# A change to a kernel

A Trainium2 kernel in raw Bass. Each change is traced through the code before it is run; then its result is given, and at the end why.

## The inputs

From the reference program:

~~~python
kernel_name = 'mk_gnn_ffn_d2_gnn_r8_f6a076'
~~~

The reference program's inputs, by name, type and shape:

~~~text
x: float32 [1250, 512]
src: int32 [40000]
dst: int32 [40000]
L0_gnn_Ws: float32 [8, 512, 64]
L0_gnn_Wb: float32 [8, 64]
L0_gnn_a_w: float32 [8, 128]
L0_gnn_a_b: float32 [8]
L0_ffn_Wg: float32 [512, 16]
L0_ffn_bg: float32 [16]
L0_ffn_We: float32 [16, 512, 512]
L0_ffn_be: float32 [16, 512]
L1_gnn_W: float32 [512, 512]
L1_gnn_b: float32 [512]
L1_ffn_Wr: float32 [512, 8]
L1_ffn_br: float32 [8]
L1_ffn_W1: float32 [8, 512, 512]
L1_ffn_b1: float32 [8, 512]
L1_ffn_W2: float32 [8, 512, 512]
L1_ffn_b2: float32 [8, 512]
~~~

## The kernel

This version passes the check below. Parts that the changes do not touch are left out, as marked.

~~~python
import math
import numpy as np
import concourse.bass as bass
from concourse import mybir
from contextlib import ExitStack
F32 = mybir.dt.float32
F16 = mybir.dt.float16
I32 = mybir.dt.int32
ALU = mybir.AluOpType
ACT = mybir.ActivationFunctionType
AX = mybir.AxisListType
P = 128
NODES, D = 1250, 512
T = (NODES + P - 1) // P
NP = T * P
LAST = NODES - (T - 1) * P
K = D // P
EDGES = 40000
CH = 3
GE = CH * P
NG = (EDGES + GE - 1) // GE
GLAST = EDGES - (NG - 1) * GE
WN = 16
NW = NP // WN
RW = WN * T
NPAIR = NG + NW - 1
LB = 8
# ... lines 28 to 34 stand in the diff
S1 = 208
SPILL = E1 * S1
NO = (NODES - S1 + P - 1) // P
ROW = D + 3 + E1
FAR = 4096
WS = 256.0
RZ = 4
BY_ACT = (1, 3, 4, 5, 7, 9)
STEEP = 1e30
RX = 4
RW32 = 6
BEGIN = {1 + t: t for t in range(T)}
B_GW = max(BEGIN) + 2
B_CS = B_GW + 2
EPS = 1e-5
SLOPE = 0.2
def gnn_ffn_kernel(nc, x_d, src_d, dst_d, Ws_d, Wb_d, aw_d, ab_d, Wg_d, bg_d, We_d, be_d, gW_d, gb_d,
                   Wr_d, br_d, W1_d, b1_d, W2_d, b2_d, out_d):
    ctx = ExitStack()
    with ctx:
        def sb(name, shape, dt=F32):
            return ctx.enter_context(nc.sbuf_tensor(name, shape, dt))
        sems = {}
        def sem(name):
            if name not in sems:
                sems[name] = ctx.enter_context(nc.semaphore(name))
            return sems[name]
        def carve(region, at, shape, dt=F32):
            n = int(np.prod(shape))
            words = n if dt in (F32, I32) else (n + 1) // 2
            v = region[:, at:at + words]
            if dt != F32:
                v = v.bitcast(dt)
            if len(shape) > 1:
                names = " ".join(f"a{i}" for i in range(len(shape)))
                v = v.rearrange(f"p ({names}) -> p {names}", **{f"a{i}": s for i, s in enumerate(shape)})
            return v, at + words
        row = sb("row", [P, T, ROW])
        x = row[:, :, 0:D]
        ident = sb("ident", [P, P])
        ident16 = sb("ident16", [P, P], F16)
        tri = sb("tri", [P, P])
        ones = sb("ones", [P, P])
        zero16 = sb("zero16", [P, 400], F16)
        xh_ring = sb("xh_ring", [P, 2, D])
        xT_ring = sb("xT_ring", [P, 2, K, P])
# ... lines 81 to 100 left out
        C, o = carve(mid, 0, [T, NP], F16)
        gWT, o = carve(mid, o, [K, D])
        free0 = o
        hp, o = carve(mid, o, [T, 2, D], F16)
# ... lines 105 to 107 left out
        z0, o = carve(mid, o, [NP], F16)
        big = sb("big", [P, E1 * K * D])
        src_i, o = carve(big, 0, [GE], I32)
        dst_i, o = carve(big, o, [GE], I32)
        lo_i, o = carve(big, o, [GE], I32)
        hi_i, o = carve(big, o, [GE], I32)
        w_i, o = carve(big, o, [GE], I32)
        lo_f, o = carve(big, o, [GE])
        q_f, o = carve(big, o, [GE])
        iota_lo, o = carve(big, o, [P], F16)
# ... lines 118 to 124 stand in the diff
        from_, o = carve(big, o, [NPAIR])
        inside, o = carve(big, o, [NPAIR])
        tv, o = carve(big, o, [NPAIR])
        wneg, o = carve(big, o, [NPAIR])
        wk, o = carve(big, o, [NPAIR], I32)
        W0, o = carve(big, o, [K, H, F])
        VP, o = carve(big, 0, [T, 2, H, 2, FE], F16)
        nacc, o = carve(big, o, [T, H, FE])
        z1, o = carve(big, o, [NP], F16)
        unit = 2 * K * D
        W32 = [carve(big, i * unit, [2, K, D])[0] for i in range(3)] + \
              [carve(mid, unit // 2 + i * unit, [2, K, D])[0] for i in range(3)]
        W16 = [[carve(big, 3 * unit + l * K * D, [2, K, D], F16)[0] for l in range(2)],
               [carve(mid, 0, [2, K, D], F16)[0], carve(mid, unit // 2 + 3 * unit, [2, K, D], F16)[0]]]
        aux = sb("aux", [P, T * D])
        thr_bc, _ = carve(aux, 0, [2, NP])
        x2T, _ = carve(aux, 0, [T, K, P])
        xs, o = carve(aux, 0, [RX, 2, ROW])
        ids, o = carve(aux, o, [RX, 2], I32)
        Wb_bc, o = carve(aux, 2 * NP, [H, F])
# ... lines 145 to 147 left out
        raw1, o = carve(aux, 2 * NP, [T, 2, FE])
        junk, o = carve(aux, o, [NP], F16)
        work = sb("work", [P, 2 * T * FE + RZ * NP // 2])
        vtmp, o = carve(work, 0, [2, T, FE])
        cz, o = carve(work, o, [RZ, NP], F16)
        xT16, o = carve(work, 0, [2, 2, K, S1], F16)
# ... lines 154 to 156 left out
        W0T, _ = carve(work, 0, [2, D])
        thrT, _ = carve(work, 0, [NP])
        hs, o = carve(work, 0, [2, D])
        rtmp, o = carve(work, o, [2, D])
        gW, _ = carve(work, 1812, [K, D])
        zero, _ = carve(work, NP, [1, ROW])
        raw = [raw0, raw1]
        zmask = [z0, z1]
        at = 0
        Wa, at = carve(small, at, [K, 2 * H])
        cb, at = carve(small, at, [2 * H])
        ab_bc, at = carve(small, at, [H])
        sc, at = carve(small, at, [T, 2 * H])
        atb, at = carve(small, at, [T, H])
        thr, at = carve(small, at, [T, H])
        asmax, at = carve(small, at, [H])
        cs, at = carve(small, at, [H])
        zz, at = carve(small, at, [T, H])
        ll, at = carve(small, at, [T, H])
        e1t, at = carve(small, at, [T, H])
        e2t, at = carve(small, at, [T, H])
        d1t, at = carve(small, at, [T, H])
        A1, at = carve(small, at, [T, H])
        A2, at = carve(small, at, [T, H])
        B1, at = carve(small, at, [T, H])
        B2, at = carve(small, at, [T, H])
        steep, at = carve(small, at, [T, H])
        grp, at = carve(small, at, [8])
        kt, at = carve(small, at, [MAXPASS])
        npass, at = carve(small, at, [1], I32)
        rden, at = carve(small, at, [H])
        msum, at = carve(small, at, [T, K])
        mean, at = carve(small, at, [K])
        gt, at = carve(small, at, [4, E0])
        gs, at = carve(small, at, [8])
        gidx, at = carve(small, at, [1], I32)
        at = 0
        lg, at = carve(small, at, [T, E1])
        mx10, at = carve(small, at, [T])
        em, at = carve(small, at, [T])
        oh, at = carve(small, at, [T, E1])
        osum, at = carve(small, at, [T, E1])
        eq, at = carve(small, at, [T, E1])
        rank, at = carve(small, at, [T])
        first, at = carve(small, at, [T])
        over, at = carve(small, at, [T])
        pos, at = carve(small, at, [T], I32)
        cmp_, at = carve(small, at, [E1, NO])
        tl, at = carve(small, at, [E1])
        cum, at = carve(small, at, [E1])
        base, at = carve(small, at, [E1])
        tcmp, at = carve(small, at, [NO, E1 - 1])
        te_f, at = carve(small, at, [NO])
        te, at = carve(small, at, [NO], I32)
        nspill, at = carve(small, at, [1], I32)
        b1o, at = carve(small, at, [K])
        gsum, at = carve(small, at, [RX, 2])
        gate, at = carve(small, at, [RX, 2])
        gate_ws, at = carve(small, at, [RX, 2])
# ... lines 216 to 218 left out
        bank = [ctx.enter_context(nc.psum_tensor(f"bank{i}", [P, 512], F32)) for i in range(8)]
        thr_d = nc.dram_tensor("thr_scratch", [H, NP], F32, kind="Internal").ap()
# ... lines 221 to 223 left out
        block = ctx.enter_context(nc.Block())
        def at_least(eng, name, value):
            if isinstance(value, int) and value <= 0:
                return
# ... lines 228 to 233 stand in the diff
        def _(sp):
            sp.wait_ge(sem("edge_pads"), 2)
            full = (NG - 1) * GE
            for i_d, i_sb in ((src_d, src_i), (dst_d, dst_i)):
                sp.dma_start(i_sb[0:NG - 1, :], i_d[0:full].rearrange("(g e) -> g e", e=GE)).then_inc(sem("ld_edges"), 16)
                sp.dma_start(i_sb[NG - 1:NG, 0:GLAST], i_d[full:EDGES].rearrange("(g e) -> g e", g=1)).then_inc(sem("ld_edges"), 16)
            for k in range(K):
                sp.dma_start(W0[:, k, :, :], Ws_d[:, k * P:(k + 1) * P, :].rearrange("h p f -> p h f")).then_inc(sem("ld_w0"), 16)
# ... lines 242 to 249 left out
            sp.dma_start(gW, gW_d.rearrange("(k p) i -> p k i", p=P)).then_inc(sem("ld_gw"), 16)
            for dst, src in ((gb_bc[:, :], gb_d.partition_broadcast(P)),
# ... lines 252 to 256 left out
                sp.dma_start(dst, src).then_inc(sem("ld_w1"), 16)
# ... lines 258 to 269 left out
            sp.dma_start(We, We_d[bass.ds(e, 1), :, :].rearrange("a (k p) o -> p (a k) o", p=P)).then_inc(sem("ld_we"), 16)
            sp.dma_start(be_bc[:, :], be_d[bass.ds(e, 1), :].rearrange("a o -> (a o)").partition_broadcast(P)).then_inc(sem("ld_we"), 16)
# ... lines 272 to 304 left out
            sp.sem_inc(sem("o_done"), 1)
            with sp.If(n > 0):
                sp.wait_ge(sem("o_scattered"), 16 * T)
                with sp.Fori(0, n) as i:
                    sp.wait_ge(sem("o_done"), i + 1)
                    sp.sem_inc(sem("sp_step"), 1)
                    e = sp.value_load(te[0:1, bass.ds(i, 1)], min_val=0, max_val=E1 - 1)
                    sp.dma_start(W32[0][:, 0, :, :], W1_d[bass.ds(e, 1), :, :].rearrange("a (k p) f -> p (a k) f", p=P)).then_inc(sem("o_ld"), 16)
                    sp.dma_start(W32[0][:, 1, :, :], W2_d[bass.ds(e, 1), :, :].rearrange("a (k p) f -> p (a k) f", p=P)).then_inc(sem("o_ld"), 16)
                    sp.dma_start(gb_bc[:, :], b2_d[bass.ds(e, 1), :].rearrange("a o -> (a o)").partition_broadcast(P)).then_inc(sem("o_ld"), 16)
                    sp.dma_start(xs[:, 0, 0, :], xp_d[bass.ds(i * P + SPILL, P), :]).then_inc(sem("o_ld"), 16)
                sp.wait_ge(sem("o_done"), n + 1)
                sp.sem_inc(sem("sp_step"), 1)
        @block.gpsimd
        def _(g):
            nc.gpsimd.memset(src_i[96:NG, :], 0).then_inc(sem("edge_pads"), 1)
            nc.gpsimd.memset(dst_i[96:NG, :], NP).then_inc(sem("edge_pads"), 1)
# ... lines 322 to 325 left out
            nc.gpsimd.memset(ident[:, :], 0.0).then_inc(sem("pc"), 1)
            g.wait_ge(sem("pc"), 2)
            nc.gpsimd.affine_select(out=tri[:, :], in_=ones[:, :], compare_op=ALU.is_gt, fill=0.0,
                                    base=0, pattern=[[1, P]], channel_multiplier=-1)
            nc.gpsimd.affine_select(out=ident[:, :], in_=ident[:, :], compare_op=ALU.not_equal, fill=1.0,
                                    base=0, pattern=[[-1, P]], channel_multiplier=1).then_inc(sem("pc"), 1)
# ... lines 332 to 334 left out
            nc.gpsimd.iota(iota_q, [[1, RW]], base=1, **kw).then_inc(sem("consts"), 1)
            nc.gpsimd.memset(C.bitcast(F32), 0.0).then_inc(sem("C_zeroed"), 1)
# ... lines 337 to 342 left out
            nc.gpsimd.affine_select(out=valid[:, :], in_=ones[:, 0:1], compare_op=ALU.is_gt, fill=0.0,
                                    base=LAST, pattern=[[0, 1]], channel_multiplier=-1)
# ... lines 345 to 348 left out
            nc.gpsimd.tensor_copy(ident16[:, :], ident[:, :]).then_inc(sem("pool_ready"), 1)
            g.wait_ge(sem("asmax"), 1)
            nc.gpsimd.partition_all_reduce(cs, asmax, P, bass.bass_isa.ReduceOp.max).then_inc(sem("cs_ready"), 1)
            g.wait_ge(sem("exps"), 1)
            g.wait_ge(sem("evacA"), T)
            def value(i):
# ... lines 355 to 357 left out
                nc.gpsimd.tensor_tensor(vtmp[:, i % 2, :, :], Wx[:, :, h, :],
                                        bc((B1, B2)[b][:, :, h], [P, T, FE]), ALU.mult).then_inc(sem("v_made"), 1)
# ... lines 360 to 364 left out
            def numer(h):
                g.wait_ge(sem("raw_made"), 4 * (h + 1))
                r = raw[h % 2]
                nc.gpsimd.tensor_tensor(r[:, :, 0, :], r[:, :, 0, :], bc(A1[:, :, h], [P, T, FE]), ALU.mult).then_inc(sem("pn"), 1)
                nc.gpsimd.tensor_tensor(r[:, :, 1, :], r[:, :, 1, :], bc(A2[:, :, h], [P, T, FE]), ALU.mult).then_inc(sem("pn"), 1)
# ... lines 370 to 383 left out
            for s in range(T):
                d = C[:, s, s * P:(s + 1) * P]
                last = nc.gpsimd.tensor_tensor(d, d, ident16[:, :], ALU.add)
            last.then_inc(sem("loops"), 1)
# ... lines 388 to 421 left out
            n = g.value_load(nspill[0:1, 0:1], min_val=0, max_val=NO)
            with g.If(n > 0):
                g.wait_ge(sem("o_pos"), 1)
                for t in range(T):
                    m = P if t < T - 1 else LAST
                    nc.gpsimd.indirect_dma_start(xp_d, bass.IndirectOffsetOnAxis(ap=pos[0:m, t:t + 1], axis=0),
                                                 row[0:m, t, :], None, bounds_check=SPILL + NO * P - 1,
                                                 oob_is_err=False).then_inc(sem("o_scattered"), 16)
                with g.Fori(0, n) as i:
                    g.wait_ge(sem("o_res"), i + 1)
                    g.sem_inc(sem("pool_step"), 1)
                    nc.gpsimd.indirect_dma_start(out_d, bass.IndirectOffsetOnAxis(ap=ids[:, 0, 0:1], axis=0),
# ... lines 434 to 436 left out
                    g.sem_inc(sem("o_done"), 1)
        @block.scalar
        def _(a):
            act = nc.scalar.activation
            def ln_sqrt(n):
                a.wait_ge(sem("ln_var"), n + 1)
                act(sd[:, n % 2:n % 2 + 1], ve[:, n % 2:n % 2 + 1], ACT.Sqrt).then_inc(sem("ln_sd"), 1)
# ... lines 444 to 455 stand in the diff
                    a.wait_ge(sem("a_zeroed"), 1)
                    flat_a = a_blk.rearrange("p b c -> p (b c)")
                    for c in range(2):
                        for h in range(2):
                            r = slice(h * F, (h + 1) * F)
                            act(flat_a[r, c * H + h::2 * H + 2], bank[5][r, 256 + c * K:256 + (c + 1) * K], ACT.Copy)
                    act(WbT, bank[5][:, 256 + 2 * K:256 + 3 * K], ACT.Copy).then_inc(sem("a_spread"), 1)
                if b < 2:
                    for k in (2 * b, 2 * b + 1):
                        a.wait_ge(sem("w0T_psum"), k + 1)
                        if k >= 2:
                            a.wait_ge(sem("w0T_used"), k - 1)
                        act(W0T[:, k % 2, :], bank[6 + k % 2][:, :], ACT.Copy).then_inc(sem("w0T_ready"), 1)
                else:
# ... lines 470 to 479 stand in the diff
                    t = BEGIN[b - 1]
                    if t >= 2:
                        a.wait_ge(sem("linA"), t - 1)
                    ln_copy(t, bank[6 + t % 2], xT_ring[:, t % 2, :, :])
                if b == B_GW:
                    for k in range(K):
                        a.wait_ge(sem("gwT_psum"), k + 1)
                        act(gWT[:, k, :], bank[6 + k % 2][:, :], ACT.Copy).then_inc(sem("gwT_ready"), 1)
                if b == B_CS:
                    for i, n in enumerate((4, 4, 2)):
                        a.wait_ge(sem("thrT_psum"), i + 1)
                        act(thrT[0:H, i * 512:i * 512 + n * P], bank[5 + i][0:H, 0:n * P], ACT.Copy).then_inc(sem("thrT_ready"), 1)
            a.wait_ge(sem("exp_in"), 1)
            act(B1, d1t, ACT.Exp)
            act(B2, d1t, ACT.Exp, scale=SLOPE)
            act(A1, e1t, ACT.Exp)
            act(A2, e2t, ACT.Exp).then_inc(sem("exps"), 1)
# ... lines 497 to 504 stand in the diff
                act(VP[:, :, 0, h, b, :], vtmp[:, i % 2, :, :], ACT.Copy).then_inc(sem("v_hi"), 1)
            def raw_copy(h):
                if h >= 2:
                    a.wait_ge(sem("nacc_made"), h - 1)
                for b in range(4):
                    n3 = min(3, T - 3 * b)
                    a.wait_ge(sem("acc_done"), h + 1)
                    act(raw[h % 2][:, 3 * b:3 * b + n3, :, :],
                        bank[4 * (h % 2) + b][:, 0:n3 * 2 * FE].rearrange("p (t b f) -> p t b f", b=2, f=FE),
                        ACT.Copy).then_inc(sem("raw_made"), 1)
# ... lines 515 to 521 left out
            a.wait_ge(sem("hist_done"), 1)
# ... lines 523 to 534 left out
            def degree(s):
                if s:
                    a.wait_ge(sem("deg_made"), s)
                act(junk, C[:, s, :], ACT.Copy, accum_out=deg[:, s:s + 1]).then_inc(sem("deg_made"), 1)
# ... lines 539 to 549 left out
            for t in range(T + 1):
# ... lines 551 to 555 left out
                if t >= 1:
                    a.wait_ge(sem("hs_made"), t)
                    act(hp[:, t - 1, 0, :], hs[:, (t - 1) % 2, :], ACT.Copy).then_inc(sem("h_hi"), 1)
            def w_hi(e, l):
# ... lines 560 to 563 left out
                if l:
                    act(w, w, ACT.Copy, scale=WS).then_inc(sem("w_scaled"), 1)
                    a.wait_ge(sem("w_scaled"), e + 1)
                act(W16[e % 2][l][:, 0, :, :], w, ACT.Copy, scale=1.0 if l else WS).then_inc(sem(f"w_hi{l}"), 1)
# ... lines 568 to 584 left out
            act(b1T[:, :, :].rearrange("p e k -> p (e k)"), bank[7][:, 0:E1 * K], ACT.Copy).then_inc(sem("b1_made"), 1)
# ... lines 586 to 592 left out
            def x_hi(e):
                if e >= 2:
                    a.wait_ge(sem("m1_done"), 2 * (e - 1))
                for q in range(2):
                    a.wait_ge(sem("xs_psum"), 2 * e + q + 1)
                    act(xT16[:, e % 2, 0, 2 * q:2 * q + 2, :], bank[q][:, 0:2 * S1].rearrange("p (k m) -> p k m", k=2),
                        ACT.Copy).then_inc(sem("x_hi"), 1)
# ... lines 600 to 625 left out
            with a.If(n > 0):
                with a.Fori(0, n) as i:
                    a.wait_ge(sem("o_ld"), 64 * i + 64)
                    a.sem_inc(sem("act_step"), 1)
                    act(xs[:, 0, 0, D + 3:ROW], xs[:, 0, 0, D + 3:ROW], ACT.Exp, accum_out=gsum[:, 0, 0:1]).then_inc(sem("o_summed"), 1)
                    a.wait_ge(sem("o_xT_psum"), i + 1)
                    a.sem_inc(sem("act_step"), 1)
                    act(xT_ring[:, 0, :, :], bank[0][:, :].rearrange("p (k m) -> p k m", k=K), ACT.Copy).then_inc(sem("o_xT"), 1)
                    a.wait_ge(sem("o_m1"), i + 1)
                    a.sem_inc(sem("act_step"), 1)
                    for f in range(K):
                        act(xT_ring[:, 1, f, :], bank[2][:, f * P:(f + 1) * P], ACT.Relu, bias=b1o[:, f:f + 1]).then_inc(sem("o_hT"), 1)
        @block.vector
        def _(v):
            V = nc.vector
            count = [0]
            def link(ins):
                count[0] += 1
                ins.then_inc(sem("dve"), 1)
                v.wait_ge(sem("dve"), count[0])
# ... lines 646 to 651 left out
            def ln_norm(n, xt, dst, keep=None):
# ... lines 653 to 658 left out
                V.tensor_scalar(dst, xt, m, r, ALU.subtract, ALU.mult).then_inc(sem("xh_made"), 1)
# ... lines 660 to 671 left out
            def evac_a(t):
                v.wait_ge(sem("linA"), t + 1)
                V.tensor_tensor(Wx[:, t, :, 0:F], bank[2 + t % 2][:, :].rearrange("p (h f) -> p h f", h=H), Wb_bc, ALU.add)
                V.tensor_tensor(sc[:, t, :], bank[4 + t % 2][:, 0:2 * H], cb, ALU.add).then_inc(sem("evacA"), 1)
            def scores():
                v.wait_ge(sem("evacA"), T)
                link(V.tensor_tensor(atb, sc[:, :, 0:H], ab_bc.unsqueeze(1).to_broadcast([P, T, H]), ALU.add))
                V.tensor_scalar(thr, atb, -1.0, None, ALU.mult).then_inc(sem("thr_made"), 1)
                V.tensor_scalar(steep, sc[:, :, H:2 * H], STEEP, None, ALU.mult)
                V.tensor_reduce(asmax, sc[:, :, H:2 * H].rearrange("p t h -> p h t"), AX.X, ALU.max).then_inc(sem("asmax"), 1)
            def exponents():
# ... lines 683 to 686 left out
                link(V.scalar_tensor_tensor(ll, zz, SLOPE, zz, ALU.mult, ALU.max))
                V.tensor_tensor(e1t, zz, ll, ALU.subtract)
                V.scalar_tensor_tensor(e2t, zz, SLOPE, ll, ALU.mult, ALU.subtract).then_inc(sem("exp_in"), 1)
# ... lines 690 to 692 left out
            link(V.tensor_scalar(kt[0:1, :], iotaK[0:1, 0:MAXPASS], float(NPAIR), None, ALU.mult))
# ... lines 694 to 696 left out
            def pair_tables(p):
# ... lines 698 to 700 left out
                V.tensor_scalar(grp[gp, 5:6], grp[gp, 5:6], -float(RW), None, ALU.mult)
                V.tensor_scalar(from_[gp, :], iotaK[gp, :], grp[gp, 3:4], None, ALU.is_ge).then_inc(sem("g2"), 1)
                v.wait_ge(sem("g2"), p + 1)
                V.scalar_tensor_tensor(inside[gp, :], iotaK[gp, :], grp[gp, 4:5], from_[gp, :], ALU.is_lt, ALU.mult)
                V.tensor_scalar(tv[gp, :], iotaK[gp, :], -float(RW), grp[gp, 5:6], ALU.mult, ALU.add).then_inc(sem("g3"), 1)
                v.wait_ge(sem("g3"), p + 1)
# ... lines 707 to 713 stand in the diff
                    V.tensor_copy(loT.rearrange("p (k j) c -> p k j c", j=CH)[:, :, j:j + n, :],
                                  bc(lo_ps[:, 0:NPAIR * n].rearrange("p (j k) -> p k j", j=n), twice(n)))
                    ins = V.tensor_scalar(qT.rearrange("p (k j) c -> p k j c", j=CH)[:, :, j:j + n, :],
                                          bc(q_ps[:, 0:NPAIR * n].rearrange("p (j k) -> p k j", j=n), twice(n)),
                                          0.0, RW + 1.0, ALU.max, ALU.min)
                ins.then_inc(sem("tables"), 1)
                v.wait_ge(sem("tables"), p + 1)
            def onehot(out, values, picked, n, width):
                shape = [P, n, width // 2, 2]
                return V.tensor_tensor(out.rearrange("p c (v two) -> p c v two", two=2),
                                       values.rearrange("p (v two) -> p v two", two=2).unsqueeze(1).to_broadcast(shape),
                                       picked.unsqueeze(2).to_broadcast(shape), ALU.is_equal)
            def onehots(base, off, slot, depth):
# ... lines 727 to 744 stand in the diff
                if b in BEGIN:
                    ln_stats(BEGIN[b], x[:, BEGIN[b], :])
                onehots(b * LB, b * LB, b % 2, 2)
                if b - 1 in BEGIN:
                    t = BEGIN[b - 1]
                    ln_norm(t, x[:, t, :], xh_ring[:, t % 2, :])
                if b - 3 in BEGIN:
# ... lines 752 to 774 stand in the diff
                for s in range(T):
                    i = h * T + s
                    if i >= RZ:
                        v.wait_ge(sem("cz_used"), i - RZ + 1)
                    if s in BY_ACT:
                        m = h * len(BY_ACT) + BY_ACT.index(s)
                        v.wait_ge(sem("z_made"), m + 1)
                        V.tensor_tensor(cz[:, i % RZ, :], zmask[m % 2], C[:, s, :], ALU.mult).then_inc(sem("cz_made"), 1)
                    else:
                        V.scalar_tensor_tensor(cz[:, i % RZ, :], thr_bc[:, h % 2, :], sc[:, s, H + h:H + h + 1],
                                               C[:, s, :], ALU.is_le, ALU.mult).then_inc(sem("cz_made"), 1)
            v.wait_ge(sem("nacc_made"), H)
            def token_sum(t):
                v.wait_ge(sem("xT_ready"), T + t + 1)
                V.tensor_reduce(msum[:, t, :], x2T[:, t, :, :], AX.X, ALU.add)
            for t in range(T):
                v.wait_ge(sem("U_done"), t + 1)
                for g2 in range(2):
                    hh = slice(4 * g2, 4 * g2 + 4)
                    ins = V.tensor_tensor(num[:, hh, :], bank[2 * (t % 2) + g2][:, 0:4 * FE].rearrange("p (h f) -> p h f", f=FE),
                                          bc(A2[:, t, hh], [P, 4, FE]), ALU.mult)
# ... lines 796 to 800 left out
                link(V.tensor_tensor(num[:, :, 0:F], num[:, :, 0:F], bc(rden, [P, H, F]), ALU.mult))
# ... lines 802 to 815 left out
            V.tensor_scalar(mean, mean, 1.0 / NODES, None, ALU.mult).then_inc(sem("mean_ready"), 1)
# ... lines 817 to 840 left out
            def message(t):
# ... lines 842 to 846 left out
                V.tensor_scalar(hs[:, t % 2, :], hs[:, t % 2, :], dis[:, t:t + 1], None, ALU.mult).then_inc(sem("hs_made"), 1)
# ... lines 848 to 852 left out
            def split_w1(e):
                v.wait_ge(sem("w_hi0"), e + 1)
                w = W16[e % 2][0]
                V.scalar_tensor_tensor(w[:, 1, :, :], W32[e % RW32][:, 0, :, :], WS, w[:, 0, :, :],
                                       ALU.mult, ALU.subtract).then_inc(sem("w_lo0"), 1)
# ... lines 858 to 938 left out
            def result(e):
                r = e % RX
                v.wait_ge(sem("b2_used"), e + 1)
                for j, m in enumerate((P, S1 - P)):
                    v.wait_ge(sem("m2_done"), 2 * e + j + 1)
                    V.scalar_tensor_tensor(xs[0:m, r, j, 0:D], bank[4 + 2 * (e % 2) + j][0:m, :], gate_ws[0:m, r, j:j + 1],
                                           xs[0:m, r, j, 0:D], ALU.mult, ALU.add).then_inc(sem("res_made"), 1)
# ... lines 946 to 966 left out
            with v.If(n > 0):
# ... lines 968 to 974 left out
                with v.Fori(0, n) as i:
                    v.wait_ge(sem("o_ld"), 64 * i + 64)
                    v.sem_inc(sem("dve_step"), 1)
# ... lines 978 to 980 left out
                    V.tensor_scalar(xh_ring[:, 0, :], xs[:, 0, 0, 0:D], xs[:, 0, 0, D:D + 1], xs[:, 0, 0, D + 1:D + 2],
                                    ALU.subtract, ALU.mult).then_inc(sem("o_normed"), 1)
                    v.wait_ge(sem("o_normed"), i + 1)
                    v.sem_inc(sem("dve_step"), 1)
                    v.wait_ge(sem("o_summed"), i + 1)
                    v.sem_inc(sem("dve_step"), 1)
                    V.reciprocal(gate[:, 0, 0:1], gsum[:, 0, 0:1]).then_inc(sem("o_gate"), 1)
                    v.wait_ge(sem("o_gate"), i + 1)
                    v.sem_inc(sem("dve_step"), 1)
                    V.scalar_tensor_tensor(xs[:, 0, 0, 0:D], gb_bc[:, :], gate[:, 0, 0:1],
                                           xs[:, 0, 0, 0:D], ALU.mult, ALU.add).then_inc(sem("o_bias"), 1)
                    v.wait_ge(sem("o_bias"), i + 1)
                    v.sem_inc(sem("dve_step"), 1)
                    v.wait_ge(sem("o_m2"), i + 1)
                    v.sem_inc(sem("dve_step"), 1)
                    V.scalar_tensor_tensor(xs[:, 0, 0, 0:D], bank[4][:, :], gate[:, 0, 0:1],
                                           xs[:, 0, 0, 0:D], ALU.mult, ALU.add).then_inc(sem("o_res"), 1)
        @block.tensor
        def _(pe):
            mm = nc.tensor.matmul
            def transposes(src, b, name):
                for k in range(K):
                    ins = nc.tensor.transpose(b[:, k * P:(k + 1) * P], src[:, k * P:(k + 1) * P], ident[:, :])
                ins.then_inc(sem(name), 1)
            def tile_T(n, src, b):
                pe.wait_ge(sem("xh_made"), n + 1)
                if n >= 2:
                    pe.wait_ge(sem("xT_ready"), n - 1)
                transposes(src, b, "xt_psum")
            def linear(lhs, rhs, out, name=None):
                for k in range(K):
                    ins = mm(out, lhs[:, k, :], rhs(k), start=k == 0, stop=k == K - 1)
                if name:
                    ins.then_inc(sem(name), 1)
            pe.wait_ge(sem("pc"), 3)
# ... lines 1016 to 1030 stand in the diff
                for k in range(K):
                    if k >= 2:
                        pe.wait_ge(sem("gwT_ready"), k - 1)
                    for o in range(K):
                        ins = nc.tensor.transpose(bank[6 + k % 2][:, o * P:(o + 1) * P], gW[:, o, k * P:(k + 1) * P], ident[:, :])
                    ins.then_inc(sem("gwT_psum"), 1)
            def thresholds():
                pe.wait_ge(sem("thr_made"), 1)
                pe.wait_ge(sem("gwT_ready"), K)
                for i, n in enumerate((4, 4, 2)):
                    for q in range(n):
                        ins = nc.tensor.transpose(bank[5 + i][0:H, q * P:(q + 1) * P], thr[:, 4 * i + q, :], ident[:, :])
                    ins.then_inc(sem("thrT_psum"), 1)
            def pair_matmuls(p):
                pe.wait_ge(sem("picks"), p + 1)
                for j in range(CH):
                    e = slice(j * P, (j + 1) * P)
                    o = slice(j % 2 * NPAIR, (j % 2 + 1) * NPAIR)
                    lo_ps, q_ps = table_banks(j)
                    mm(lo_ps[:, o], lo_f[0:NG, e], inside[0:NG, :], start=True, stop=True)
# ... lines 1051 to 1063 stand in the diff
                    pe.wait_ge(sem("ld_a"), 16 * 3)
                    for c in range(3):
                        ins = nc.tensor.transpose(bank[5][:, 256 + c * K:256 + (c + 1) * K], a_nat[0:K, c, :, :].rearrange("b h f -> b (h f)"),
                                                  ident[0:K, 0:K])
                    ins.then_inc(sem("a_psum"), 1)
                else:
                    pe.wait_ge(sem("a_spread"), 1)
                    weights_of(2 * b - 2)
                    weights_of(2 * b - 1)
                if b < 2:
                    for k in (2 * b, 2 * b + 1):
                        transposes(W0[:, k, :, :].rearrange("p h f -> p (h f)"), bank[6 + k % 2], "w0T_psum")
                else:
                    for i in range(K):
                        ins = mm(bank[5][:, K * 2 * H:(K + 1) * 2 * H], WbT[:, i:i + 1].to_broadcast([P, P]), a_blk[:, i, :],
                                 start=i == 0, stop=i == K - 1)
                    ins.then_inc(sem("wa_psum"), 1)
            def weights_of(k):
                pe.wait_ge(sem("w0T_ready"), k + 1)
                for b in range(K):
# ... lines 1084 to 1111 stand in the diff
                if h >= 2:
                    pe.wait_ge(sem("raw_made"), 4 * (h - 1))
                for b in range(4):
                    w = min(3, T - 3 * b) * 2 * FE
                    mm(bank[4 * (h % 2) + b][:, 0:w], zero16[:, 0:P], zero16[:, 0:w], start=True, stop=False)
                pe.wait_ge(sem("v_lo"), 2 * h + 2)
                for s in range(T):
                    i = h * T + s
                    pe.wait_ge(sem("cz_made"), i + 1)
                    for t in range(T):
                        for part in range(2):
                            ins = mm(acc_region(h, t), cz[:, i % RZ, t * P:(t + 1) * P],
# ... lines 1124 to 1127 left out
                pe.sem_inc(sem("acc_done"), 1)
            def all_edges(t):
                if t >= 2:
                    pe.wait_ge(sem("U_used"), t - 1)
                for g2 in range(2):
                    for s in range(T):
                        for part in range(2):
                            ins = mm(bank[2 * (t % 2) + g2][:, 0:4 * FE].rearrange("p (h f) -> p h f", f=FE), C[:, s, t * P:(t + 1) * P],
# ... lines 1136 to 1152 left out
            mm(bank[7][:, 0:1], ones[0:1, :], gs[0:1, 4:5], start=True, stop=True).then_inc(sem("gate_bc"), 1)
            pe.wait_ge(sem("ld_we"), 32)
            def ff(t):
                pe.wait_ge(sem("xT_ready"), T + t + 1)
# ... lines 1157 to 1159 left out
            def lin_c(t):
                pe.wait_ge(sem("xT_ready"), 2 * T + t + 1)
# ... lines 1162 to 1181 left out
            def lin_d(t):
                pe.wait_ge(sem("xT_ready"), 3 * T + t + 1)
# ... lines 1184 to 1208 left out
            mm(bank[6][:, 0:E1], ones[:, :], osum[:, T - 1, :], start=True, stop=True).then_inc(sem("total_psum"), 1)
            nc.tensor.transpose(bank[7][:, 0:E1 * K], b1_nat[:, :], ident[0:E1 * K, 0:E1 * K]).then_inc(sem("b1_psum"), 1)
# ... lines 1211 to 1257 left out
            with pe.If(n > 0):
                with pe.Fori(0, n) as i:
                    pe.wait_ge(sem("o_normed"), i + 1)
                    pe.sem_inc(sem("pe_step"), 1)
# ... lines 1262 to 1265 left out
                    pe.sem_inc(sem("pe_step"), 1)
# ... lines 1267 to 1272 left out
                    pe.sem_inc(sem("pe_step"), 1)
# ... lines 1274 to 1277 left out
def kernel(**inputs):
# ... lines 1279 to 1282 left out
    for name in _INS:
        a = np.ascontiguousarray(inputs[name])
        arrays[f"in_{name}"] = a
        args.append(nc.dram_tensor(f"in_{name}", a.shape, mybir.dt.from_np(a.dtype), kind="ExternalInput").ap())
    args.append(nc.dram_tensor("out", (NODES, D), F32, kind="ExternalOutput").ap())
# ... lines 1288 to 1290 left out
~~~

## The check

Each version is built for the chip and then run in the instruction-level simulator with its race detector on. The run must end, and the outputs must be finite and agree with the reference within bounds. A version can fail by a data race, a semaphore race, a deadlock, NaN or inf, wrong values, a read of memory that it has not written, or a refusal by the build. The simulator fills memory that was never written with NaN and refuses most reads of bytes that still belong to an earlier tile. The race detector takes semaphore waits and drains, with what follows from them, as order. Queue order serves between TensorE's matmuls and transposes, except in the row-tile case below; on another engine it does not order a compute instruction's write after an earlier compute instruction's read, whatever the distance. It also counts as data races, when nothing orders them, two engines on one PSUM bank and 32-partition quadrant, reads included; two matmuls from different row tiles of one tiling mode into one bank and quadrant; and two Pool instructions in which different Q7 cores both read or both write the same 16 partitions, the cores being counted from each operand's start partition. A wait on an engine's compute instruction covers its earlier compute instructions. Most reads of SBUF or PSUM bytes last written under another tensor's name are refused, padding included.

## Change 1, to the kernel above

~~~diff
--- before.py
+++ after.py
@@ -28,7 +28,6 @@
 LC = LB * CH
 NB = NPAIR // LB
 MAXPASS = (NG * NW + NPAIR - 1) // NPAIR
-RS = 2 * LB
 H, F = 8, 64
 FE = F + 1
 E0, E1 = 16, 8
@@ -118,7 +117,6 @@
         iota_q, o = carve(big, o, [RW], F16)
         L_ring, o = carve(big, o, [2, LC, P], F16)
         R_ring, o = carve(big, o, [2, LC, RW], F16)
-        stage, o = carve(big, o, [RS, T, WN], F16)
         loT, o = carve(big, o, [NPAIR * CH, 2], F16)
         qT, o = carve(big, o, [NPAIR * CH, 2], F16)
         iotaK, o = carve(big, o, [NPAIR])
@@ -228,6 +226,13 @@
             eng.wait_ge(sem(name), value)
         def bc(ap, shape):
             return ap.unsqueeze(len(ap.shape)).to_broadcast(shape)
+        def targets(engine, off):
+            _, at = nc.values_load_multi_w_load_instructions(
+                wk[0:1, bass.ds(off, LB)], engines=[engine], min_val=0, max_val=NP - WN,
+                skip_runtime_bounds_check_because="the groups' windows come from targets in 0 to NP, clipped to the last window")
+            return at
+        def counts_at(at):
+            return C[:, :, bass.ds(at, WN)]
         def acc_region(h, t):
             return bank[4 * (h % 2) + t // 3][:, (t % 3) * 2 * FE:(t % 3 + 1) * 2 * FE]
         @block.sync
@@ -444,12 +449,13 @@
             def ln_copy(n, b, dst):
                 a.wait_ge(sem("xt_psum"), n + 1)
                 act(dst, b[:, :].rearrange("p (k m) -> p k m", k=K), ACT.Copy).then_inc(sem("xT_ready"), 1)
-            def stage_batch(base, slot, depth):
+            def write_batch(base, at, middle):
                 for k in range(LB):
                     a.wait_ge(sem("counted"), base + (k + 1))
-                    at_least(a, "added", base + (k + 1 - depth))
-                    act(stage[:, slot * LB + k, :, :], bank[k % 2][:, 0:RW].rearrange("p (d s) -> p s d", s=T),
-                        ACT.Copy).then_inc(sem("staged"), 1)
+                    act(counts_at(at[k]), bank[k % 2][:, 0:RW].rearrange("p (d s) -> p s d", s=T),
+                        ACT.Copy).then_inc(sem("written"), 1)
+                    if k == LB // 2 - 1:
+                        middle()
             def score_weights(b):
                 if b == 0:
                     a.wait_ge(sem("a_psum"), 1)
@@ -470,10 +476,15 @@
                     a.wait_ge(sem("wa_psum"), 1)
                     act(Wa.rearrange("p k c -> p (k c)"), bank[5][:, 0:K * 2 * H], ACT.Copy)
                     act(cb, bank[5][:, K * 2 * H:(K + 1) * 2 * H], ACT.Copy).then_inc(sem("wa_ready"), 1)
+            a.wait_ge(sem("tables"), 1)
+            at = [targets(mybir.EngineType.Activation, 0)]
             for b in range(NB):
                 if b in BEGIN:
                     ln_sqrt(BEGIN[b])
-                stage_batch(b * LB, b % 2, RS)
+                def middle():
+                    if b + 1 < NB:
+                        at.append(targets(mybir.EngineType.Activation, (b + 1) * LB))
+                write_batch(b * LB, at[b], middle)
                 if b < 3:
                     score_weights(b)
                 if b - 1 in BEGIN:
@@ -497,8 +508,12 @@
             n = a.value_load(npass[0:1, 0:1], min_val=1, max_val=MAXPASS)
             with a.If(n > 1):
                 with a.Fori(1, n) as p:
+                    a.wait_ge(sem("tables"), p + 1)
+                    a.sem_inc(sem("act_step"), 1)
                     with a.Fori(0, NB) as i:
-                        stage_batch(p * NPAIR + i * LB, 0, LB)
+                        write_batch(p * NPAIR + i * LB, targets(mybir.EngineType.Activation, i * LB), lambda: None)
+            a.wait_ge(sem("written"), n * NPAIR)
+            a.sem_inc(sem("hist_done"), 1)
             def hi(i):
                 h, b = divmod(i, 2)
                 a.wait_ge(sem("v_made"), i + 1)
@@ -707,7 +722,7 @@
                 V.tensor_scalar(grp[gp, 3:4], grp[gp, 3:4], -float(NPAIR), None, ALU.add)
                 V.tensor_tensor(wneg[gp, :], tv[gp, :], inside[gp, :], ALU.mult).then_inc(sem("picks"), 1)
                 v.wait_ge(sem("table_psum"), p + 1)
-                V.tensor_scalar(wk[0:1, :], bank[4][0:1, 0:NPAIR], -1.0 / RW, 0.25, ALU.mult, ALU.add)
+                V.tensor_scalar(wk[0:1, :], bank[4][0:1, 0:NPAIR], -1.0 / T, 0.25, ALU.mult, ALU.add)
                 twice = lambda n: [P, NPAIR, n, 2]
                 for n, j in ((2, 0), (1, 2)):
                     lo_ps, q_ps = table_banks(j)
@@ -727,18 +742,7 @@
                 at_least(v, "counted", base - (depth - 1) * LB)
                 onehot(L_ring[:, slot, :, :], iota_lo, loT[:, bass.ds(off * CH, LC), :], LC, P)
                 onehot(R_ring[:, slot, :, :], iota_q, qT[:, bass.ds(off * CH, LC), :], LC, RW).then_inc(sem("onehots"), LB)
-            def windows(off):
-                return [v.value_load(wk[0:1, bass.ds(off + k, 1)], min_val=0, max_val=NW - 1) for k in range(LB)]
-            def add_batch(base, at, slot):
-                for k in range(LB):
-                    v.wait_ge(sem("staged"), base + (k + 1))
-                    at_least(v, "added", base + k)
-                    if not isinstance(base, int):
-                        v.sem_inc(sem("dve_step"), 1)
-                    dst = C[:, :, bass.ds(at[k] * WN, WN)]
-                    V.tensor_tensor(dst, dst, stage[:, slot * LB + k, :, :], ALU.add).then_inc(sem("added"), 1)
             pair_tables(0)
-            v.wait_ge(sem("C_zeroed"), 1)
             for b in range(NB):
                 if b == 1:
                     v.wait_ge(sem("ld_x"), 32)
@@ -752,23 +756,16 @@
                     evac_a(BEGIN[b - 3])
                     if BEGIN[b - 3] == T - 1:
                         scores()
-                if b:
-                    add_batch((b - 1) * LB, windows((b - 1) * LB), (b - 1) % 2)
             exponents()
-            add_batch((NB - 1) * LB, windows((NB - 1) * LB), (NB - 1) % 2)
             v.wait_ge(sem("npass_ready"), 1)
             n = v.value_load(npass[0:1, 0:1], min_val=1, max_val=MAXPASS)
             with v.If(n > 1):
                 with v.Fori(1, n) as p:
-                    v.wait_ge(sem("added"), p * NPAIR)
+                    v.wait_ge(sem("written"), p * NPAIR)
                     pair_tables(p)
                     v.sem_inc(sem("dve_step"), 1)
                     with v.Fori(0, NB) as i:
                         onehots(p * NPAIR + i * LB, i * LB, 0, 1)
-                        v.sem_inc(sem("dve_step"), 1)
-                        add_batch(p * NPAIR + i * LB, windows(i * LB), 0)
-            v.wait_ge(sem("added"), n * NPAIR)
-            v.sem_inc(sem("hist_done"), 1)
             v.wait_ge(sem("hist_done"), 1)
             for h in range(H):
                 v.wait_ge(sem(f"thr_ld{h % 2}"), 16 * (h // 2 + 1))
@@ -1016,15 +1013,18 @@
             pe.wait_ge(sem("n_ready"), 1)
             mm(bank[5][0:NG, 0:1], tri[0:NG, 0:NG], grp[0:NG, 2:3], start=True, stop=True)
             mm(bank[4][0:1, 32:33], ones[0:NG, 0:1], grp[0:NG, 2:3], start=True, stop=True).then_inc(sem("rb_psum"), 1)
-            def lin_a(t):
-                if t == 0:
-                    pe.wait_ge(sem("wa_ready"), 1)
-                pe.wait_ge(sem("xT_ready"), t + 1)
-                if t >= 2:
-                    pe.wait_ge(sem("evacA"), t - 1)
-                xT = xT_ring[:, t % 2, :, :]
-                linear(xT, lambda k: W0[:, k, :, :].rearrange("p h f -> p (h f)"), bank[2 + t % 2][:, :])
-                linear(xT, lambda k: Wa[:, k, :], bank[4 + t % 2][:, 0:2 * H], "linA")
+            def lin_a(t, k):
+                if k == 0:
+                    if t == 0:
+                        pe.wait_ge(sem("wa_ready"), 1)
+                    pe.wait_ge(sem("xT_ready"), t + 1)
+                    if t >= 2:
+                        pe.wait_ge(sem("evacA"), t - 1)
+                xT = xT_ring[:, t % 2, k, :]
+                mm(bank[2 + t % 2][:, :], xT, W0[:, k, :, :].rearrange("p h f -> p (h f)"), start=k == 0, stop=k == K - 1)
+                ins = mm(bank[4 + t % 2][:, 0:2 * H], xT, Wa[:, k, :], start=k == 0, stop=k == K - 1)
+                if k == K - 1:
+                    ins.then_inc(sem("linA"), 1)
             def second_weights():
                 pe.wait_ge(sem("xT_ready"), T)
                 pe.wait_ge(sem("ld_gw"), 16)
@@ -1051,13 +1051,16 @@
                     mm(q_ps[:, o], q_f[0:NG, e], inside[0:NG, :], start=True, stop=False)
                     mm(q_ps[:, o], ones[0:NG, :], wneg[0:NG, :], start=False, stop=True)
                 mm(bank[4][0:1, 0:NPAIR], ones[0:NG, 0:1], wneg[0:NG, :], start=True, stop=True).then_inc(sem("table_psum"), 1)
-            def count_pair(base, slot, k):
+            def count(base, slot, k):
                 pe.wait_ge(sem("onehots"), base + (k + 1))
-                at_least(pe, "staged", base + (k - 1))
+                at_least(pe, "written", base + (k - 1))
                 for j in range(CH):
-                    ins = mm(bank[k % 2][:, 0:RW], L_ring[:, slot, k * CH + j, :], R_ring[:, slot, k * CH + j, :],
-                             start=j == 0, stop=j == CH - 1)
-                ins.then_inc(sem("counted"), 1)
+                    mm(bank[k % 2][:, 0:RW], L_ring[:, slot, k * CH + j, :], R_ring[:, slot, k * CH + j, :],
+                       start=j == 0, stop=False)
+            def merge(base, k, at):
+                at_least(pe, "written", base + k)
+                mm(bank[k % 2][:, 0:RW].rearrange("p (d s) -> p s d", s=T), ident16[:, :], counts_at(at[k]),
+                   start=False, stop=True).then_inc(sem("counted"), 1)
             def score_weights(b):
                 if b == 0:
                     pe.wait_ge(sem("ld_w0"), 16 * (K + 2))
@@ -1084,28 +1087,45 @@
                     ins = mm(bank[5][:, k * 2 * H:(k + 1) * 2 * H], W0T[:, k % 2, b * P:(b + 1) * P], a_blk[:, b, :],
                              start=b == 0, stop=b == K - 1)
                 ins.then_inc(sem("w0T_used"), 1)
+            def between(b, k):
+                if k < K and b - 2 in BEGIN:
+                    lin_a(BEGIN[b - 2], k)
+                if k == K and b - 1 in BEGIN:
+                    t = BEGIN[b - 1]
+                    tile_T(t, xh_ring[:, t % 2, :], bank[6 + t % 2])
+                if k == LB - 2:
+                    if b < 3:
+                        score_weights(b)
+                    if b == B_GW:
+                        second_weights()
+                    if b == B_CS:
+                        thresholds()
             pair_matmuls(0)
+            pe.wait_ge(sem("tables"), 1)
+            pe.wait_ge(sem("C_zeroed"), 1)
+            pe.wait_ge(sem("pool_ready"), 1)
+            at = targets(mybir.EngineType.PE, 0)
+            count(0, 0, 0)
             for b in range(NB):
                 for k in range(LB):
-                    count_pair(b * LB, b % 2, k)
-                    if k == LB // 2 - 1 and b - 2 in BEGIN:
-                        lin_a(BEGIN[b - 2])
-                if b < 3:
-                    score_weights(b)
-                if b - 1 in BEGIN:
-                    t = BEGIN[b - 1]
-                    tile_T(t, xh_ring[:, t % 2, :], bank[6 + t % 2])
-                if b == B_GW:
-                    second_weights()
-                if b == B_CS:
-                    thresholds()
+                    merge(b * LB, k, at)
+                    if k + 1 < LB:
+                        count(b * LB, b % 2, k + 1)
+                    elif b + 1 < NB:
+                        at = targets(mybir.EngineType.PE, (b + 1) * LB)
+                        count((b + 1) * LB, (b + 1) % 2, 0)
+                    between(b, k)
             n = pe.value_load(npass[0:1, 0:1], min_val=1, max_val=MAXPASS)
             with pe.If(n > 1):
                 with pe.Fori(1, n) as p:
                     pair_matmuls(p)
+                    pe.wait_ge(sem("tables"), p + 1)
+                    pe.sem_inc(sem("pe_step"), 1)
                     with pe.Fori(0, NB) as i:
+                        at = targets(mybir.EngineType.PE, i * LB)
                         for k in range(LB):
-                            count_pair(p * NPAIR + i * LB, 0, k)
+                            count(p * NPAIR + i * LB, 0, k)
+                            merge(p * NPAIR + i * LB, k, at)
             pe.wait_ge(sem("hist_done"), 1)
             pe.wait_ge(sem("thrT_ready"), 3)
             for h in range(H):
~~~

### Trace

1. Hunks in order.
 - Constants: `RS` goes.
 - Carve: `stage` goes from `big`; later carves move down.
 - Helpers: `targets(engine, off)` loads LB=8 window offsets from `wk`; `counts_at(at)` is `C[:, :, at:at+WN]`.
 - ACT: `stage_batch` becomes `write_batch`, which copies bank k%2 straight to C and increments `written`. `middle` loads the next offsets at k=3. The main loop, the multi-pass loop and `hist_done` move here.
 - DVE: `wk` scale is -1/T instead of -1/RW; `add_batch`, `windows` and the `C_zeroed` wait go.
 - PE: `lin_a(t, k)` is split per k. `count_pair` becomes `count` and `merge` (identity matmul of C into bank k%2). `between(b, k)` places `lin_a`, `tile_T`, `score_weights`, `second_weights` and `thresholds` inside the batch. The multi-pass loop is rewritten.

2. Constants. NG = ceil(40000/384) = 105, NW = 1280/16 = 80, NPAIR = 184, NB = 23, T = 10, RW = 160, K = 4. BEGIN maps b = 1..10 to t = 0..9. B_GW = 10+2 = 12 and B_CS = 14, both below NB.

3. Offsets. Is `wk` still a legal start? `tv` steps by -160 per window, so -1/10 gives 16w + 0.25, at most 1264 = NP-WN, as the new bound says. DVE writes `wk` before the instruction that increments `tables`; ACT and PE both wait `tables` >= 1 before the first load. Closed.

4. Accumulation. `count` for pair 0 opens bank 0 with start=True at j=0, then two adds, and `merge(0,0)` adds C with start=False. Per the Trainium skill's PSUM page, first_mm clears the bits of the whole bank on the quadrants written; the matmuls issued between one pair's `count` and its `merge` use banks 2 to 7 in `between` and leave this bank's bits alone. In the main loop `count` of pair k+1 goes to the other bank. Output `p (d s) -> p s d` is 10 by 16, equal to the moving operand's 10 by 16; fp16 identity and fp16 C match. Closed.

5. C ordering. `merge` k waits `written` >= base+k, so the preceding pair's write landed. ACT write k waits `counted` >= base+k+1, raised by that merge. The Pool memset of C is ordered through PE's `C_zeroed` wait and then `counted`. ident16 is ordered by `pool_ready`. Bank reuse: `count` of pair k waits `written` >= base+k-1, so pair k-2's read of that bank is over. Closed.

6. One-hot ring. `onehots` for batch b waits `counted` >= (b-1)*8, so batch b-2, which used the same slot, is fully merged; a merge follows its counts on PE. PE's early `count((b+1)*8, ..., 0)` needs `onehots(b+1)`, which needs `counted` >= b*8, already reached by the end of batch b. No cycle here.

7. `lin_a`, first trip t=0 at b=3, k=0..3. It needs `wa_ready`, which ACT makes after `write_batch` 2. That needs `counted` 24, reached before b=3. Last trip t=9 at b=12 needs `xT_ready` 10, from ACT's end of b=11. `evacA` >= 8 comes from DVE iteration 11. The groups in banks 2/3 and 4/5 are closed at k=3, before anything at k=6. Closed.

8. `tile_T` at k=4 of b: `xh_made` t+1 comes from DVE iteration b, after `onehots(b)`. ACT reads it only after `write_batch(b)`, and `tile_T` for n >= 2 asks for `xT_ready` n-1, made by ACT two iterations earlier. Closed.

9. `score_weights` at k=6. Does PE need ACT work from the same b? For b=0 the printed lines wait on loads and then issue W0 transposes 0 and 1. For b=1, `a_spread` and `w0T_ready` 1 and 2 come from ACT's end of b=0. For b=2, `w0T_ready` 3 and 4 come from ACT's end of b=1. All lie one batch back. Closed.

10. `second_weights` at b=12, k=6, same question. PE order: `merge(96, 6)`, `count(96, 0, 7)`, then `between(12, 6)`. The loop runs `for k in range(K): if k >= 2: pe.wait_ge(sem("gwT_ready"), k - 1)`. Rows k=0 and 1 go out into banks 6 and 7, and `gwT_psum` reaches 2. At k=2 PE waits `gwT_ready` >= 1.
 Who raises `gwT_ready`? Only the ACT lines under `if b == B_GW:`, which follow `write_batch(b * LB, at[b], middle)` in the same ACT iteration.
 Can ACT leave `write_batch` 12? Its last trip, k=7, has `a.wait_ge(sem("counted"), base + (k + 1))`, i.e. 96+8 = 104. `counted` rises by 1 only in `merge`. PE has issued merges 0..102, so it stands at 103. Merge 103 is `merge(96, 7, at)`, the k=7 trip, after `between(12, 6)` returns.
 So PE waits for `gwT_ready` 1, ACT waits for `counted` 104, and each producer stands behind the other's wait in its own in-order stream. `middle` runs at k=3 and only loads offsets, so it gives no way out. Before the change all eight `count_pair` calls preceded `second_weights`, so ACT could finish its batch and copy.

11. Could the cycle depend on timing or data? B_GW is a Python constant, and both waits are unconditional in the first pass. DVE then also stops: `onehots` for batch 14 needs `counted` 104. Every schedule stops here.

12. `thresholds` at b=14, k=6 waits `thr_made` (DVE b=13) and `gwT_ready` 4 (ACT b=12) and has no wait inside its transposes, so alone it would close. The multi-pass loop alternates `count` and `merge` with no such block. `hist_done` is raised by ACT after `written` n*NPAIR; that is sound, but not reached.

13. Weighing. C ordering, the bank groups and the offsets hold on the printed lines. Some neighbouring lines, such as the Pool work before `pool_ready`, are left out, and no earlier fault shows in the printed ones. The certain fault is the cycle of step 10, on every schedule, in batch 12 before any output is written. The forecast is a deadlock between PE at `gwT_ready` >= 1 and ACT at `counted` >= 104.

Verdict before the run: it deadlocks (chance of passing: 3 in 100).

### Result

The version deadlocked.

~~~text
DeadlockException: Deadlock detected!
simulate(): machine quiescent with 33 timeline(s) still parked — deadlock:
  core 0 I-11200: parked on SemWait { wait: SyncWait { sync_type: semaphore, id: 174, ant_name: Some("counted"), wait_mode: sem_ge_imm, wait_value: Some(104), wait_reg: None }, receive_overhead_ns: 4 }
  core 0 I-266: parked on SemWait { wait: SyncWait { sync_type: semaphore, id: 151, ant_name: Some("exps"), wait_mode: sem_ge_imm, wait_value: Some(1), wait_reg: None }, receive_overhead_ns: 8 }
  core 0 I-3168: parked on SemWait { wait: SyncWait { sync_type: semaphore, id: 174, ant_name: Some("counted"), wait_mode: sem_ge_imm, wait_value: Some(104), wait_reg: None }, receive_overhead_ns: 7 }
[cut]
~~~

## Trying a fix

Step 10 found this fault. The message shows two entries parked on `counted` >= 104, where merge 103 is the missing increment; the `exps` entry is downstream. The entry for `gwT_ready` is likely in the cut part. The repair must issue merge 103 before `second_weights`.

~~~diff
--- before.py
+++ after.py
@@ -1097,8 +1097,8 @@
                     if b < 3:
                         score_weights(b)
-                    if b == B_GW:
-                        second_weights()
                     if b == B_CS:
                         thresholds()
+                if k == LB - 1 and b == B_GW:
+                    second_weights()
             pair_matmuls(0)
             pe.wait_ge(sem("tables"), 1)
~~~

`between(12, 7)` follows merge 103, so `counted` reaches 104, ACT leaves its batch and raises `gwT_ready`. The early count of pair 104 needs only `written` 103 and one-hots gated by `counted` 96. Its open group in bank 0 is untouched by transposes into banks 6 and 7. `thresholds` comes two batches later. The remaining risk is a race or wrong value in later phases that the deadlock hid; the printed orderings make a pass likely. Chance of passing: 82 in 100.

The patched version passed the check.

The pass confirms that the order of merge 103 and `second_weights` was the fault, and that `thresholds` and `hist_done` complete; the patched version was not run on a chip. The patch cures the cycle. With it PE issues no merge of batch 13 until ACT has copied two rows of `gWT`. Copying those rows in ACT before its last write of batch 12 was another place to mend, so it was not necessary that merge 103 come before `second_weights`, as the text before the patch had it. Whether the multi-pass loop ran is not shown.

## Why change 1 failed

The rule comes from the code's in-order instruction streams: a semaphore wait holds back everything later in its own stream, the increments that its partner needs included. Before the change the partner's whole batch was already counted when the handshake began. A chip would hang too (not run); the hangs page of the Trainium skill names unsatisfiable semaphore waits as a cause.

The trace in hindsight. Step 10 decided it: "So PE waits for `gwT_ready` 1, ACT waits for `counted` 104". Step 11 also holds: batch 14's `onehots` wait for 14·8 − 8 = 104. The closed steps on `lin_a`, `tile_T` and `score_weights`, and step 12 on `thresholds` and `hist_done`, are supported by the patched version, which ran to the end; whether its data entered the multi-pass loop is not shown. No second fault was named, and none appeared. Part of the Pool work before `pool_ready` lay in left-out lines, and step 13 said so.

To carry over. When a block with an internal handshake is moved inside a batch, check that the partner engine can reach its half before the batch's remaining increments; if it must finish the batch first, no wait in the block may need what the partner does after that batch, unless the block follows the batch's last increment.
